# A change to a kernel

A Trainium2 kernel in raw Bass. Each change is traced through the code before it is run; then its result is given, and at the end why.

## The inputs

From the reference program:

~~~python
kernel_name = 'mk_adaln_attn_ffn_d2_seqx_r4_9964f8'
~~~

The reference program's inputs, by name, type and shape:

~~~text
x: float32 [2, 1024, 256]
cond_64: float32 [2, 64]
fside_16xSxS_0: float32 [16, 1024, 1024]
mask_BxS_bk0: bool [2, 1024]
mask_BxS_bf1: bool [2, 1024]
L0_cond_wt: float32 [8, 256]
L0_cond_wg: float32 [8, 64]
L0_cond_w_gate: float32 [8, 256, 128]
L0_cond_w_up: float32 [8, 256, 128]
L0_cond_w_down: float32 [8, 128, 256]
L0_cond_sw_gate: float32 [256, 256]
L0_cond_sw_up: float32 [256, 256]
L0_cond_sw_down: float32 [256, 256]
L0_attn_Wq: float32 [256, 256]
L0_attn_Wkv: float32 [256, 512]
L0_attn_Wo: float32 [256, 256]
L0_cond2_g_in: float32 [256]
L0_cond2_null_attn_bias: float32 [16]
L0_cond2_Wq: float32 [256, 1024]
L0_cond2_Wkv: float32 [256, 128]
L0_cond2_Wo: float32 [1024, 256]
L0_cond2_g_out: float32 [256]
L0_ffn_w1: float32 [1024, 256]
L0_ffn_conv_w: float32 [1024, 1, 3]
L0_ffn_conv_b: float32 [1024]
L0_ffn_w2: float32 [256, 1024]
L1_cond_g_norm: float32 [256]
L1_cond_Wq: float32 [256, 1024]
L1_cond_Wkv: float32 [256, 128]
L1_cond_q_scale: float32 [64]
L1_cond_k_scale: float32 [64]
L1_cond_null_attn_bias: float32 [16]
L1_cond_w0: float32 [1, 256]
L1_cond_b0: float32 [256]
L1_cond_g0: float32 [256]
L1_cond_w1: float32 [256, 256]
L1_cond_b1: float32 [256]
L1_cond_g1: float32 [256]
L1_cond_w2: float32 [256, 16]
L1_cond_b2: float32 [16]
L1_cond_Wout: float32 [1024, 256]
L1_cond_g_out: float32 [256]
L1_attn_Wq: float32 [256, 128]
L1_attn_Wk: float32 [256, 128]
L1_attn_Wv: float32 [256, 128]
L1_attn_Wo: float32 [128, 256]
L1_cond2_g_in: float32 [256]
L1_cond2_null_attn_bias: float32 [16]
L1_cond2_Wq: float32 [256, 1024]
L1_cond2_Wkv: float32 [256, 128]
L1_cond2_Wo: float32 [1024, 256]
L1_cond2_g_out: float32 [256]
L1_ffn_Wr: float32 [256, 8]
L1_ffn_W1: float32 [8, 256, 1024]
L1_ffn_b1: float32 [8, 1024]
L1_ffn_W2: float32 [8, 1024, 256]
L1_ffn_b2: float32 [8, 256]
~~~

## The kernel

This version passes the check below. Parts that the changes do not touch are left out, as marked.

~~~python
from contextlib import ExitStack, contextmanager
import numpy as np
import concourse.bass as bass
from concourse import mybir
F32 = mybir.dt.float32
BF16 = mybir.dt.bfloat16
U32 = mybir.dt.uint32
I32 = mybir.dt.int32
U8 = mybir.dt.uint8
F32R = mybir.dt.float32r
ALU = mybir.AluOpType
ACT = mybir.ActivationFunctionType
AX = mybir.AxisListType
P = 128
B, S, D = 2, 1024, 256
# ... lines 16 to 18 left out
GRP = 512
# ... lines 20 to 39 left out
def low(nc, out, whole, part):
    return nc.vector.tensor_tensor(r32(out), whole, part, ALU.subtract)
def hold(engine, taken):
    engine.sem_inc(taken, 1)
# ... lines 44 to 91 left out
    steps, rooted, normed, smooth, turned, freed = (m.sem(f"{name}_{s}") for s in
                                                    ("steps", "rooted", "normed", "smooth", "turned", "freed"))
# ... lines 94 to 135 left out
def stage_moe0(nc, m, d):
    E, HM, K, TS = 8, 128, 2, EXPERT_TILES
    NK = K * NT
    ROWS, STORES, LEAD = 6, 4, 2
# ... lines 140 to 176 left out
    before = m.sb("moe0_before", [P, P], BF16, r + 8864)
# ... lines 178 to 207 left out
    small, weights, shared_weights, turned, freed, g_wide, logits, steps, exped, made = (m.sem("moe0_" + s) for s in (
        "small_loaded", "weights_loaded", "shared_loaded", "turned", "freed", "g_wide", "logits", "steps", "exped", "made"))
# ... lines 210 to 216 left out
    stored = [m.sem(f"moe0_result_stored{i}") for i in range(STORES)]
# ... lines 218 to 222 left out
    with nc.Block() as block:
        @block.sync
        def _(sp):
# ... lines 226 to 233 left out
            for s in range(TS):
                sp.wait_ge(kept, s + 1)
                sp.dma_start(d["moe0_y"][s * P:(s + 1) * P, :], result[s % STORES][:, :]).then_inc(stored[s % STORES], 16)
            for i in range(STORES):
                sp.wait_ge(stored[i], 16 * len(range(i, TS, STORES)))
        @block.gpsimd
        def _(pool):
# ... lines 241 to 260 left out
            for i in range(STORES):
                pool.wait_ge(stored[i], 16 * len(range(i, TS, STORES)))
# ... lines 263 to 268 left out
        def _(pe):
# ... lines 270 to 279 left out
            def shared_up(n):
                for i in range(2):
                    for part in range(2):
                        for c in range(DC):
                            last = nc.tensor.matmul(m.S[i][:, part * GRP:(part + 1) * GRP], w_in[:, E + i, c, part, :],
# ... lines 285 to 368 left out
        def _(act_):
# ... lines 370 to 404 left out
            def keep(s):
                act_.wait_ge(down, s + 1)
                if s >= STORES:
                    act_.wait_ge(stored[s % STORES], 16 * (s // STORES))
# ... lines 409 to 532 left out
def plan(units, heads, per_head, ahead, first, last):
    R, U = heads * per_head, len(units)
    end = U if last or not ahead else U + 2
    steps, chunk = [], 0
    if not ahead:
        for r in range(R):
            steps += [("row", 0, r), ("exp", 0, r)]
    blocks_of = [q0 + per_head for _, q0 in units]
# ... lines 541 to 547 left out
    for n, blocks in enumerate(blocks_of):
# ... lines 549 to 556 left out
        for kb in range(blocks):
            late = []
            while placed < len(rows) and placed * span < (kb + 1) * len(rows):
                steps.append(("row", n + 1, rows[placed]))
# ... lines 561 to 567 left out
            if kb == 0:
                steps.append(("den", n))
# ... lines 570 to 580 left out
def first_steps(R):
    steps = [("proj", 0), ("halves", 0), ("proj", 1), ("halves", 1)]
    for r in range(R):
        steps += [("row", 0, r), ("exp", 0, r)]
    return steps
def stage_attention(nc, m, d, a):
    H, PH, U = a.heads, a.per_head, len(a.units)
    R, W = H * PH, P // H
    body, CH = plan(a.units, H, PH, a.ahead, not a.ahead, False)
    EX = 1 if a.ahead else 0
    UPI = U * (EX + R)
# ... lines 592 to 599 left out
    qk, added, exped, turned, by_a, by_d, null_arg, null_exp, den, inv, wide, spread, spread_sb, done, pick, pick_pool = (
        m.sem(f"{n_}_{s}") for s in ("qk", "added", "exped", "turned", "copied_act", "copied_dve", "null_arg",
                                     "null_exp", "den", "inv", "inv_wide", "spread", "spread_sb", "done", "pick", "pick_pool"))
    at = a.at
    Pr = []
    for i in range(2):
        Pr.append([])
        for r in range(R):
            L = max((q0 + r % PH + 1) * P for _, q0 in a.units[i::2])
# ... lines 609 to 620 left out
    def blk(n, r):
        h, s = divmod(r, PH)
        b, q0 = a.units[n % U]
        return h, b, q0 + s
    def use(it, n, k):
        if k < EX:
            at_ = n * (EX + R) - R if n else 0
        else:
            at_ = n * (EX + R) + EX + k
            if EX == 0 or n == U - 1 and isinstance(it, int) and it == a.iters - 1:
# ... lines 631 to 638 left out
    def whole(engine, run):
# ... lines 640 to 644 left out
        run(0, plan(a.units, H, PH, True, True, False)[0])
        with engine.Fori(1, a.iters - 1) as it:
            run(it, body)
        run(a.iters - 1, plan(a.units, H, PH, True, False, True)[0])
# ... lines 649 to 656 left out
    def live(n, kb):
        return max(0, kb - a.units[n % U][1])
# ... lines 659 to 662 left out
    with nc.Block() as block:
# ... lines 664 to 668 left out
        def _(pool):
            def run(it, steps):
# ... lines 671 to 674 left out
                for step in steps:
                    if step[0] == "proj" and a.pool_proj is not None:
                        a.pool_proj(pool, it, step[1])
                    if step[0] == "null":
                        if a.ahead:
                            a.pool_unit(pool, it, step[1], ("proj", U) in steps)
                    if step[0] == "den":
                        n = step[1]
                        pool.wait_ge(inv, it * U + n + 1)
                        if before(it, n):
                            pool.wait_ge(spread, it * U + n - 1)
# ... lines 686 to 690 left out
                if not a.ahead:
                    pool.wait_ge(done, (it + 1) * U)
# ... lines 693 to 696 left out
        def _(pe):
            def attend(it, n, kb, c):
                b, q0 = a.units[n % U]
                copied(pe, it, c)
                if kb == 0 and before(it, n):
                    pe.wait_ge(done, it * U + n - 1)
# ... lines 703 to 707 left out
                if kb == q0 + PH - 1:
                    pe.wait_ge(wide, it * U + n + 1)
# ... lines 710 to 713 left out
            def run(it, steps):
                if not a.ahead:
                    a.tensor_first(pe, it)
                for step in steps:
                    if step[0] == "proj":
                        a.tensor_proj(pe, it, step[1])
                    elif step[0] == "row":
# ... lines 721 to 733 left out
                    elif step[0] == "chunk":
                        _, n, kb, c = step
                        if kb == 0:
                            pe.wait_ge(exped, it * U * R + (n + 1) * R)
# ... lines 738 to 744 left out
                    elif step[0] == "attend":
                        attend(it, *step[1:])
                if not a.ahead:
                    pe.wait_ge(done, (it + 1) * U)
            whole(pe, run)
        @block.scalar
        def _(act):
            def run(it, steps):
                if not a.ahead:
                    a.scalar_first(act, it)
                for step in steps:
# ... lines 756 to 766 left out
                    elif step[0] == "chunk" and by_act[step[3]]:
# ... lines 768 to 771 left out
                    elif step[0] == "null" and a.null:
                        n = step[1]
                        act.wait_ge(null_arg, it * U + n + 1)
                        nc.scalar.activation(nulle[n % 2][:, :], nulla[n % 2][:, :], ACT.Exp).then_inc(null_exp, 1)
                    elif step[0] == "fin":
                        n = step[1]
                        act.wait_ge(spread, it * U + n + 1)
                        if n >= 1 or before(it, 0):
                            act.wait_ge(done, it * U + n)
# ... lines 781 to 783 left out
        def _(dve):
            def run(it, steps):
                if not a.ahead:
                    a.vector_first(dve, it)
                for step in steps:
                    if step[0] == "proj":
                        a.vector_proj(dve, it, step[1])
                    if step[0] == "row":
# ... lines 792 to 803 left out
                    elif step[0] == "chunk" and not by_act[step[3]]:
# ... lines 805 to 808 left out
                    elif step[0] == "null" and a.null:
# ... lines 810 to 814 left out
                    elif step[0] == "den":
                        n = step[1]
                        total = rsum[n % 2]
                        dve.wait_ge(exped, it * U * R + (n + 1) * R)
                        if a.null:
                            dve.wait_ge(null_exp, it * U + n + 1)
                            nc.vector.tensor_tensor(dn[n % 2][:, :], rsum[n % 2][:, :], nulle[n % 2][:, :],
                                                    ALU.add).then_inc(den, 1)
                            dve.wait_ge(den, it * U + n + 1)
                            total = dn[n % 2]
                        if before(it, n):
                            dve.wait_ge(wide, it * U + n - 1)
                        nc.vector.reciprocal(rinv[n % 2][:, :], total[:, :]).then_inc(inv, 1)
                    elif step[0] == "out":
                        n = step[1]
                        b, q0 = a.units[n % U]
                        dve.wait_ge(spread_sb, it * U + n + 1)
                        nc.vector.tensor_tensor(a.output(it + n // U, b, q0), m.O[n % 2][:, 0:PH * P], RS[:, :],
                                                ALU.mult).then_inc(done, 1)
            whole(dve, run)
def stage_project_norm(nc, m, name, proj, src, dst, xt, g_row, g_ready, at, also=None, more=None):
    k = norm_buffers(m, at, name)
    k.nmean = m.sb(name + "_nmean", [P, NT], F32, at + NORM_BYTES)
    rowed, rowed_sb, ready, taken, stats, averaged, varied, rooted, inverted, shifted, centred, normed, turned, freed = (
        m.sem(f"{name}_{s}") for s in ("row", "row_sb", "ready", "taken", "stats", "averaged", "varied", "rooted", "inverted",
                                       "shifted", "centred", "normed", "turned", "freed"))
    finished, per_tile = (normed, 1) if more is None else (more.finished, more.per_tile)
    with nc.Block() as block:
# ... lines 843 to 847 left out
        def _(pe):
            def turn(g):
# ... lines 850 to 857 left out
            if proj is not None:
                pe.wait_ge(*proj.loaded)
                n = proj.n_chunks
                if proj.row is not None:
                    for c in range(n):
                        last = nc.tensor.matmul(m.O[0][:, 0:D], proj.row.nv_wide[:, :], proj.w[:, c, :], start=(c == 0), stop=(c == n - 1))
                    last.then_inc(rowed, 1)
                for t in range(NT):
                    if t >= 4:
                        pe.wait_ge(taken, t - 3)
# ... lines 868 to 873 left out
                    if t in (9, 13):
                        turn((t - 9) // 4)
            for g in range(2 if proj is not None else 0, NG):
                turn(g)
        @block.vector
        def _(dve):
            def close(g):
                tiles = slice(4 * g, 4 * g + 4)
                dve.wait_ge(rooted, g + 1)
                nc.vector.reciprocal(k.rstd[:, tiles], k.std[:, tiles]).then_inc(inverted, 1)
                dve.wait_ge(inverted, g + 1)
                nc.vector.scalar_tensor_tensor(k.nmean[:, tiles], k.mv[:, tiles, 0], -1.0, k.rstd[:, tiles],
                                               ALU.mult, ALU.mult).then_inc(shifted, 1)
            def weigh(t):
                dve.wait_ge(centred, t + 1)
                nc.vector.tensor_tensor(dst[:, t, :], dst[:, t, :], g_row[:, :], ALU.mult).then_inc(normed, 1)
            def finish(t):
                g = t // 4 - 1
                if t % 4 == 0:
                    close(g)
                elif t % 4 < 3:
                    weigh(4 * g + 2 * (t % 4) - 2)
                    weigh(4 * g + 2 * (t % 4) - 1)
                elif more is not None:
                    dve.wait_ge(normed, 4 * g + 4)
                    more.group(dve, g)
            if proj is not None and proj.row is not None:
                dve.wait_ge(rowed, 1)
                nc.vector.tensor_copy(proj.row.out[:, :], m.O[0][:, 0:D]).then_inc(rowed_sb, 1)
                dve.wait_ge(rowed_sb, 1)
            for t in range(NT):
                if proj is not None:
                    dve.wait_ge(ready, t + 1)
                    nc.vector.tensor_tensor(src[:, t, :], m.SH[t % 4][:, 0:D],
                                            proj.row.out[:, :] if proj.row is not None else src[:, t, :], ALU.add).then_inc(taken, 1)
                    dve.wait_ge(taken, t + 1)
                nc.vector.bn_stats(k.bn[:, t, :], src[:, t, :]).then_inc(stats, 1)
                dve.wait_ge(stats, t + 1)
                nc.vector.bn_aggr(k.mv[:, t, :], k.bn[:, t, :]).then_inc(averaged, 1)
                if t == 0:
                    dve.wait_ge(*g_ready)
                if t >= 4:
                    finish(t)
                if t % 4 == 3:
                    dve.wait_ge(averaged, t + 1)
                    nc.vector.tensor_scalar(k.std[:, t - 3:t + 1], k.mv[:, t - 3:t + 1, 1], EPS, None, ALU.add).then_inc(varied, 1)
                if more is not None:
                    more.vector(dve, t)
            for t in range(NT, NT + 4):
                finish(t)
        @block.scalar
        def _(act):
            def keep(g):
                for c in range(DC):
                    act.wait_ge(turned, DC * g + c + 1)
                    nc.scalar.copy(xt[:, c, g * GRP:(g + 1) * GRP], m.T[c][:, :]).then_inc(freed, 1)
            for g in range(NG):
                tiles = slice(4 * g, 4 * g + 4)
                if g >= 2:
                    keep(g - 2)
                act.wait_ge(varied, g + 1)
                nc.scalar.activation(k.std[:, tiles], k.std[:, tiles], ACT.Sqrt).then_inc(rooted, 1)
                act.wait_ge(shifted, g + 1)
                for t in range(4 * g, 4 * g + 4):
                    nc.scalar.activation(dst[:, t, :], src[:, t, :], ACT.Identity, bias=k.nmean[:, t:t + 1],
                                         scale=k.rstd[:, t:t + 1]).then_inc(centred, 1)
            keep(NG - 2)
            keep(NG - 1)
def causal_units(per_head):
    return [(b, q0) for b in range(B) for q0 in range(0, QB, per_head)]
def attn0_order(units):
    area = QB * (QB + 1) // 2
    steps, late, waiting = [], [], None
    def maxima(u):
        jobs, turn = [], None
        for qb in range(QB):
            for first in (range(0, 4, 2) if qb < 4 else range(4)):
                jobs.append(("max", u, qb, first))
                if turn is not None and len(jobs) == turn:
                    jobs.append(("turn", u, 0))
            if qb == 3:
                turn = len(jobs) + 3
# ... lines 956 to 972 stand in the diff
                for step in due:
                    steps.append(step)
                    if step[0] == "den":
                        late.append(("spread", step[1]))
                if waiting is not None:
                    steps.append(("attend",) + waiting)
                    if waiting[2] == 4 * waiting[1] + 3:
                        steps.append(("save", 2 * waiting[0] + waiting[1]))
                        late.append(("den", 2 * waiting[0] + waiting[1]))
                waiting = (u, G, kb)
        steps += queue
    last = 2 * units - 1
    return steps + [("attend",) + waiting] + late + [("save", last), ("den", last), ("spread", last)]
def stage_attn0(nc, m, d):
    H, G4, HD, W, VS = 16, 4, 16, 32, 20
    IT, U = H // G4, H // G4 * B
    at = m.R
    VA = m.sb("attn0_va", [P, NT, H * VS + W - VS], F32, at)
    at += 21248
    QS = [m.sb(f"attn0_q{i}", [P, 2, G4, GRP], F32, at + i * 16384) for i in range(3)]
    at += 3 * 16384
    KS = [m.sb(f"attn0_k{i}", [P, G4, S], F32, at + i * 16384) for i in range(3)]
    at += 3 * 16384
    PT = [m.sb(f"attn0_pt{i}", [P, G4, GRP], F32, at + i * 8192) for i in range(3)]
    cut = [m.sb(f"attn0_cut{i}", [P, 2, GRP], F32, at + i * 4096) for i in range(6)]
    at += 3 * 8192
    OS = [m.sb(f"attn0_sums{i}", [P, GRP], F32, at + i * 2048) for i in range(2)]
    wq = m.sb("attn0_wq", [P, DC, D], F32, at)
    wk = m.sb("attn0_wk", [P, DC, D], F32, at + 2048)
    wv = m.sb("attn0_wv", [P, DC, D], F32, at + 4096)
    at += 4096
    RB = [m.sb(f"attn0_rb{i}", [P, 4, P], F32, at + i * 2048) for i in range(2)]
    at += 4096
    causal = m.sb("attn0_causal", [P, P], F32, at)
    mask = m.sb("attn0_mask", [P, P], F32, at + 512)
    unit = m.sb("attn0_unit", [P, P], F32, at + 1024)
    at += 1536
    m_high = [m.sb(f"attn0_max_high{i}", [16, P], F32, at + i * 512) for i in range(2)]
    m_low = [m.sb(f"attn0_max_low{i}", [16, P], F32, at + 1024 + i * 512) for i in range(2)]
    at += 2048
    mx = [m.sb(f"attn0_max{i}", [P, 16], F32, at + i * 64) for i in range(2)]
    rinv = [m.sb(f"attn0_rinv{i}", [P, 16], F32, at + 128 + i * 64) for i in range(2)]
    OT = m.attn0_out
    w_loaded, turned, freed, projected, halved, halves_taken, valued, v_taken, padded, cleared, constants, masked = (
        m.sem("attn0_" + s) for s in ("w_loaded", "turned", "freed", "projected", "halved", "halves_taken", "valued", "v_taken",
                                      "padded", "cleared", "constants", "masked"))
    stored = [m.sem(f"attn0_stored{i}") for i in range(6)]
    stacked = [m.sem(f"attn0_stacked{i}") for i in range(3)]
    made, used, max_cut, scored, exped, attended, saved, inverted, widened, normed = (
        m.sem("attn0_" + s) for s in ("slot_made", "slot_used", "max_cut", "scored", "exped", "attended", "sums_saved",
                                      "inverted", "widened", "normed"))
    max_rows = [m.sem(f"attn0_max_rows{i}") for i in range(2)]
    steps = attn0_order(U)
    slots = [s for s in steps if s[0] in ("max", "turn", "den", "spread")]
    slot_of = {s: i for i, s in enumerate(slots)}
    score_of = {s: i for i, s in enumerate(s for s in steps if s[0] == "scores")}
    chunk_of = {s[1:]: i for i, s in enumerate(s for s in steps if s[0] == "attend")}
    r = lambda x: x.bitcast(F32R)
    def live(G, kb):
        return max(0, kb - 4 * G) * P
    def maxima_until(u, G):
        return 1 + max(i for s, i in slot_of.items() if s[0] == "max" and s[1] == u and s[2] // 4 == G)
    with nc.Block() as block:
        @block.sync
        def _(sp):
            for w, src in ((wq, d["L0_attn_Wq"]), (wk, d["L0_attn_Wkv"][:, 0:D]), (wv, d["L0_attn_Wkv"][:, D:2 * D])):
                sp.dma_start(w[:, :, :], src.rearrange("(c p) n -> p c n", p=P)).then_inc(w_loaded, 16)
            sp.dma_start(m.attn0_wo[:, :, :], d["attn0_wo"].rearrange("(c p) n -> p c n", p=P)).then_inc(m.attn0_wo_loaded, 16)
            def store(j):
                c, g, which = j // 8, j % 8 // 2, j % 2
                sp.wait_ge(halved, 2 * (j + 1))
                dst = (d["attn0_q"], d["attn0_k"])[which][:, c * P:(c + 1) * P, g * GRP:(g + 1) * GRP]
                sp.dma_start(dst.rearrange("a p n -> p a n"), cut[j % 6][:, :, :]).then_inc(stored[j % 6], 16)
            def load(u):
                it, b, i = u // B, u % B, u % 3
                if u >= 3:
                    sp.wait_ge(scored, score_of[("scores", u - 3, 1, QB - 1, G4 - 1)] + 1)
                    sp.dma_start((QS[i][HD * 4:HD * 4 + 2, :, :, :]), (QS[i][HD * 4 + 2:HD * 4 + 4, :, :, :])).then_inc(stacked[i], 16)
                rows = slice(it * G4 * HD, (it + 1) * G4 * HD)
                for p in range(4):
                    part = slice(p * HD, (p + 1) * HD)
                    q = d["attn0_q"][p // 2, rows, b * S:(b + 1) * S]
                    k = d["attn0_k"][p % 2, rows, b * S:(b + 1) * S]
                    for G in range(2):
                        sp.dma_start((QS[i][part, G, :, :]), (q.rearrange("(h p) (g n) -> g p h n", p=HD, n=GRP)[G])).then_inc(stacked[i], 16)
                    sp.dma_start((KS[i][part, :, :]), (k.rearrange("(h p) n -> p h n", p=HD))).then_inc(stacked[i], 16)
# ... lines 1059 to 1069 stand in the diff
            load(0)
            for j in range(8, 16):
                store(j)
# ... lines 1073 to 1084 stand in the diff
        def _(pool):
            nc.gpsimd.memset(causal[:, :], 0.0).then_inc(masked, 1)
            pool.wait_ge(masked, 1)
            nc.gpsimd.affine_select(out=causal[:, :], in_=causal[:, :], compare_op=ALU.is_ge, fill=FAR,
                                    base=0, pattern=[[-1, P]], channel_multiplier=1).then_inc(masked, 1)
            heads = VA[:, :, 0:H * VS].rearrange("p t (h w) -> p t h w", w=VS)
            nc.gpsimd.memset(heads[:, :, :, HD:HD + 1], 1.0).then_inc(padded, 1)
            nc.gpsimd.memset(heads[:, :, :, HD + 1:VS], 0.0).then_inc(padded, 1)
            nc.gpsimd.memset(VA[:, :, H * VS:], 0.0).then_inc(padded, 1)
            pool.wait_ge(padded, 3)
            for i in range(3):
                nc.gpsimd.memset(QS[i][64:P, :, :, :], 0.0).then_inc(cleared, 1)
                nc.gpsimd.memset(KS[i][64:P, :, :], 0.0).then_inc(cleared, 1)
            pool.wait_ge(cleared, 6)
            for i in range(3):
# ... lines 1100 to 1106 stand in the diff
                        pool.wait_ge(made, slot_of[("spread", gi - 2)] + 1)
                    nc.gpsimd.tensor_copy(RB[gi % 2][:, :, :].rearrange("p b (h w) -> p b h w", w=W),
                                          rinv[gi % 2][:, :].rearrange("p (b h) -> p b h", h=G4).unsqueeze(3)
                                          .broadcast_to([P, 4, G4, W])).then_inc(widened, 1)
        @block.tensor
        def _(pe):
            def project(j):
                c, g, which = j // 8, j % 8 // 2, j % 2
                if j >= 4:
                    pe.wait_ge(halves_taken, j - 3)
                for k in range(DC):
                    last = nc.tensor.matmul(m.SH[j % 4][:, :], (wq, wk)[which][:, k, c * P:(c + 1) * P],
                                            m.XT[:, k, g * GRP:(g + 1) * GRP], start=(k == 0), stop=(k == DC - 1))
                last.then_inc(projected, 1)
            turn_tensor(nc, pe, m, m.Y, turned, freed)
            pe.wait_ge(freed, DC * NG)
            pe.wait_ge(w_loaded, 48)
            for j in range(8):
                project(j)
            for t in range(NT):
                if t >= 2:
                    pe.wait_ge(v_taken, t - 1)
                for k in range(DC):
                    last = nc.tensor.matmul(m.O[t % 2][:, 0:D], m.XT[:, k, t * P:(t + 1) * P], wv[:, k, :],
                                            start=(k == 0), stop=(k == DC - 1))
                last.then_inc(valued, 1)
            for j in range(8, 16):
                project(j)
            pe.wait_ge(halves_taken, 16)
            pe.wait_ge(v_taken, NT)
            pe.wait_ge(padded, 3)
            pe.wait_ge(cleared, 9)
            pe.wait_ge(constants, 2)
            def slot(step):
                k = slot_of[step]
                if k >= 2:
                    pe.wait_ge(used, k - 1)
                return m.S[k % 2]
            for step in steps:
                if step[0] == "max":
                    _, u, qb, first = step
                    if qb == 0 and first == 0:
                        pe.wait_ge(stacked[u % 3], 16 * (12 * (u // 3 + 1) + u // 3))
                    out, L = slot(step), (qb + 1) * P
                    for h in range(first, first + (2 if qb < 4 else 1)):
                        queries = r(QS[u % 3][:, qb // 4, h, qb % 4 * P:(qb % 4 + 1) * P])
                        at_ = (h - first) * GRP
                        for lo in range(0, L, GRP):
                            hi = min(lo + GRP, L)
                            nc.tensor.matmul(out[:, at_ + lo:at_ + hi], queries, r(KS[u % 3][:, h, lo:hi]),
                                             start=True, stop=(hi < L))
                        last = nc.tensor.matmul(out[:, at_ + L - P:at_ + L], r(unit[:, :]), r(mask[:, :]), start=False, stop=True)
                    last.then_inc(made, 1)
                elif step[0] == "turn":
                    _, u, G = step
                    out = slot(step)
                    pe.wait_ge(used, maxima_until(u, G))
                    nc.tensor.transpose(out[0:16, 0:P], mx[G][:, :], m.ident[:, :]).then_inc(made, 1)
                elif step[0] == "scores":
                    _, u, G, kb, h = step
                    i, s0 = score_of[step], live(G, kb)
                    if kb == 0 and h == 0:
                        pe.wait_ge(max_rows[G], 32 * (u + 1))
                    if i >= 2:
                        pe.wait_ge(exped, i - 1)
                    out = m.T[i % 2]
                    last = nc.tensor.matmul(out[:, s0:GRP], r(KS[u % 3][:, h, kb * P:(kb + 1) * P]), r(QS[u % 3][:, G, h, s0:GRP]),
                                            start=True, stop=(kb < 4 * G))
                    if kb >= 4 * G:
                        last = nc.tensor.matmul(out[:, s0:s0 + P], r(mask[:, :]), r(unit[:, :]), start=False, stop=True)
                    last.then_inc(scored, 1)
                elif step[0] == "attend":
                    _, u, G, kb = step
                    i, s0, gi = chunk_of[step[1:]], live(G, kb), 2 * u + G
                    pe.wait_ge(exped, G4 * (i + 1))
                    if kb == 0 and gi >= 2:
                        pe.wait_ge(saved, gi - 1)
                    for h in range(G4):
                        col = (u // B * G4 + h) * VS
                        last = nc.tensor.matmul(m.O[gi % 2][h * W:(h + 1) * W, s0:GRP], VA[:, u % B * QB + kb, col:col + W],
                                                PT[i % 3][:, h, s0:GRP], start=(kb == 0), stop=(kb == 4 * G + 3))
                    last.then_inc(attended, 1)
                elif step[0] == "den":
# ... lines 1190 to 1196 left out
                elif step[0] == "spread":
# ... lines 1198 to 1204 left out
        def _(act):
            turn_scalar(nc, act, m, m.XT, turned, freed)
            for step in steps:
# ... lines 1208 to 1214 left out
                elif step[0] == "save":
# ... lines 1216 to 1222 left out
        def _(dve):
# ... lines 1224 to 1226 left out
            def halve(j):
                whole, parts = m.SH[j % 4][:, :], cut[j % 6]
                dve.wait_ge(projected, j + 1)
                if j >= 6:
                    dve.wait_ge(stored[j % 6], 16 * (j // 6))
# ... lines 1232 to 1250 left out
            for step in steps:
                if step[0] not in ("max", "turn", "den", "spread"):
# ... lines 1253 to 1256 left out
                if step[0] == "max":
                    _, u, qb, first = step
                    L, col = (qb + 1) * P, first * 4 + qb % 4
                    if first == 0 and qb % 4 == 0 and u >= 1:
                        dve.wait_ge(made, slot_of[("turn", u - 1, qb // 4)] + 1)
# ... lines 1262 to 1266 left out
                elif step[0] == "turn":
                    _, u, G = step
                    if u >= 1:
                        dve.wait_ge(max_rows[G], 32 * u)
                    nc.vector.tensor_scalar(r(m_high[G][:, :]), src[0:16, 0:P], -1.0, None, ALU.mult).then_inc(max_cut, 1)
                    dve.wait_ge(max_cut, 2 * (2 * u + G) + 1)
                    nc.vector.scalar_tensor_tensor(r(m_low[G][:, :]), src[0:16, 0:P], -1.0, m_high[G][:, :],
                                                   ALU.mult, ALU.subtract).then_inc(max_cut, 1)
                    dve.wait_ge(max_cut, 2 * (2 * u + G) + 2)
                    hold(nc.vector, used)
                elif step[0] == "den":
# ... lines 1278 to 1283 left out
                elif step[0] == "spread":
# ... lines 1285 to 1291 left out
HEADS, HD = 16, 64
PAIRS = HEADS // 2
SIDE_AT = [sum((q + 1) * P for q in range(qb)) for qb in range(QB + 1)]
MQA_UNITS = [(pair, b, q0) for pair in range(PAIRS) for b in range(B) for q0 in range(0, QB, 2)]
# ... lines 1296 to 1304 left out
    for u, (_, _, q0) in enumerate(MQA_UNITS):
# ... lines 1306 to 1315 left out
def mqa_order():
    places, need = mqa_ring()
    rows = [(u, r) for u in range(len(MQA_UNITS)) for r in range(4)]
    steps, spreads, waiting = [], [], []
    ahead, finished, chunk, n_groups = 0, -1, 0, 0
    def place(limit, most):
        nonlocal ahead
        exps = []
        while rows and len(exps) < most and need[rows[0]] <= finished:
# ... lines 1325 to 1328 left out
            steps.append(("row",) + rows[0])
# ... lines 1330 to 1338 left out
    for u, (_, _, q0) in enumerate(MQA_UNITS):
        for g in range(0, q0 + 2, 2):
            if g == 0:
                steps.append(("null", u))
            for kb in (g, g + 1):
                steps.append(("turn", u, kb, chunk))
# ... lines 1345 to 1347 left out
            if g == 0:
                steps.append(("den", u))
# ... lines 1350 to 1355 left out
            while len(waiting) > 4:
# ... lines 1357 to 1362 left out
def stage_mqa_queries(nc, m, d, name, q):
    Q1, K1, KW, K2, V, W0, SA, null_t, nk = q.Q1, q.K1, q.KW, q.K2, q.V, q.W0, q.SA, q.null_t, q.nk
    cut, wkv, wq_all, wn, nv, nv_row, nv_wide, NB, mask = q.cut, q.wkv, q.wq_all, q.wn, q.nv, q.nv_row, q.nv_wide, q.NB, q.mask
    stored, loaded, load_queries = q.stored, q.loaded, q.load_queries
# ... lines 1367 to 1374 left out
    with nc.Block() as block:
        @block.sync
        def _(sp):
            first = {7: 0, 11: 2}
            for j in range(JOBS):
                pair, g = divmod(j, NG)
                sp.wait_ge(q_low, j + 1)
                sp.dma_start(d["mqa_q"][:, pair * P:(pair + 1) * P, g * GRP:(g + 1) * GRP].rearrange("a p n -> p a n"),
                             cut[j % Q_CUTS][:, :, :]).then_inc(stored[j % Q_CUTS], 16)
# ... lines 1384 to 1434 left out
        def _(act):
# ... lines 1436 to 1439 left out
            def cut_high(j, whole):
                if j >= Q_CUTS:
                    act.wait_ge(stored[j % Q_CUTS], 16 * (j // Q_CUTS))
# ... lines 1443 to 1487 left out
def stage_mqa_cosine(nc, m, d, name, q):
# ... lines 1489 to 1513 left out
    with nc.Block() as block:
        @block.sync
        def _(sp):
            sp.dma_start(nb_row[:, :], q.null_bias.rearrange("(a n) -> a n", a=1).broadcast_to([P, HEADS])).then_inc(nb_loaded, 16)
            for t in range(NT):
                i = t % len(cut)
                sp.wait_ge(lows, t + 1)
                for which in range(2):
                    sp.dma_start(d["mqa_q"][which, :, t * P:(t + 1) * P].rearrange("(a p) n -> p a n", p=P),
                                 cut[i][:, which, :, :]).then_inc(q.stored[i], 16)
# ... lines 1524 to 1590 left out
        def _(act):
# ... lines 1592 to 1600 left out
            def cut_high(t):
                act.wait_ge(turned, t + 1)
                if t >= len(cut):
                    act.wait_ge(q.stored[t % len(cut)], 32 * (t // len(cut)))
# ... lines 1605 to 1633 left out
        def _(dve):
# ... lines 1635 to 1672 left out
            def cut_low(t):
                dve.wait_ge(highs, t + 1)
                part = lambda which: cut[t % len(cut)][:, which, :, :].rearrange("p a n -> p (a n)")
                low(nc, part(1), m.T2[:, :], part(0)).then_inc(lows, 1)
# ... lines 1677 to 1702 left out
def stage_mqa(nc, m, d, name, w, cosine):
    T = 2 * P
# ... lines 1705 to 1740 left out
    stored = [m.sem(f"{name}_q_stored{i}") for i in range(n_cuts)]
# ... lines 1742 to 1758 left out
    def load_queries(sp, u):
        pair, b, q0 = MQA_UNITS[u]
        t0, i = b * S + q0 * P, u % Q_SLOTS
        if cosine:
            for t in (t0 // P, t0 // P + 1):
                sp.wait_ge(stored[t % n_cuts], 32 * (t // n_cuts + 1))
        else:
            j = pair * NG + t0 // GRP
            sp.wait_ge(stored[j % n_cuts], 16 * (j // n_cuts + 1))
        part = [d["mqa_q"][which, pair * P:(pair + 1) * P, t0:t0 + T].rearrange("(h p) n -> p h n", p=HD) for which in range(2)]
        sp.dma_start(Q1[i][0:HD, :, :], part[0]).then_inc(q_in[i], 16)
        sp.dma_start(Q2[i][0:HD, :, :], part[1]).then_inc(q_in[i], 16)
        sp.dma_start(Q2[i][HD:P, :, :], part[0]).then_inc(q_in[i], 16)
    n_loads = [0]
    def loads(sp, ready=None):
# ... lines 1774 to 1776 left out
        row = lambda v: v.rearrange("(a n) -> a n", a=1)
        column = lambda v: v.rearrange("(n a) -> n a", a=1)
        sp.dma_start(g_in[:, :], row(w.g_in).broadcast_to([P, D])).then_inc(g_loaded, 16)
        load(g_out[:, :], row(w.g_out).broadcast_to([P, D]))
# ... lines 1781 to 1788 left out
        if cosine:
# ... lines 1790 to 1792 left out
            load(ks_row[:, :], row(w.k_scale).broadcast_to([P, HD]))
            load(qs_row[:, :], row(w.q_scale).broadcast_to([P, HD]))
# ... lines 1795 to 1821 left out
    q.stored = stored
# ... lines 1823 to 1847 left out
    a.stored = stored
# ... lines 1849 to 1856 left out
    proj, row = Parts(), Parts()
    row.nv_wide = nv_wide
    row.out = m.sb(name + "_null_row", [P, D], F32, loop_at + 20480)
    proj.n_chunks, proj.w, proj.heads, proj.row, proj.loaded = PAIRS, a.w_out, m.OT, row, (wo_loaded, 16)
    stage_project_norm(nc, m, name + "_post", proj, m.Y, m.Y, m.XT, g_out, (loaded, 16), loop_at + 21504,
                       also=w.prefetch, more=w.more)
def stage_mqa_loop(nc, m, d, name, cosine, a):
    U = len(MQA_UNITS)
    steps = mqa_order()
# ... lines 1866 to 1868 left out
    slots = [s for s in steps if s[0] in ("turn", "spread")]
    slot_of = {s: i for i, s in enumerate(slots)}
    row_of = {s[1:]: i for i, s in enumerate(s for s in steps if s[0] == "row")}
    chunks = sum(q0 + 2 for _, _, q0 in MQA_UNITS)
    last_chunk = [sum(q0 + 2 for _, _, q0 in MQA_UNITS[:u + 1]) for u in range(U)]
    at = a.loop_at
    places, _ = mqa_ring()
# ... lines 1876 to 1883 left out
    qk, added, exped, turned, by_act, by_dve, attended, null_arg, null_exp, den, inv, wide, spread, spread_sb, done = (
        m.sem(f"{name}_{s}") for s in ("qk", "added", "exped", "turned", "copied_act", "copied_dve", "attended", "null_arg",
                                       "null_exp", "den", "inv", "inv_wide", "spread", "spread_sb", "done"))
# ... lines 1887 to 1898 left out
    def slot_free(pe, step):
        k = slot_of[step] - TN
        if k >= 0 and slots[k][0] == "turn":
            copied(pe, slots[k][3])
        elif k >= 0:
# ... lines 1904 to 1908 left out
        _, u, kb, c = step
# ... lines 1910 to 1914 left out
    with nc.Block() as block:
        @block.sync
        def _(sp):
            if cosine:
                for i in range(a.n_cuts):
                    sp.wait_ge(a.stored[i], 32 * (NT // a.n_cuts))
                a.load_toep(sp, 0)
                a.load_toep(sp, 1)
            for u, (pair, b, q0) in enumerate(MQA_UNITS):
                n = u % PAIR_UNITS
                sp.wait_ge(added, 4 * (u + 1))
                if u + Q_SLOTS < U:
# ... lines 1927 to 1931 left out
            sp.wait_ge(turned, last_chunk[U - 2])
            a.load_out(sp)
        @block.gpsimd
        def _(pool):
# ... lines 1936 to 1946 left out
            for step in steps:
                if step[0] == "row" and step[2] == 0 and not cosine:
# ... lines 1949 to 1953 left out
                if step[0] == "den":
# ... lines 1955 to 1962 left out
        def _(pe):
            c32 = lambda x: x.bitcast(F32R)
            for step in steps:
                if step[0] == "row":
# ... lines 1967 to 1982 left out
                elif step[0] == "turn":
# ... lines 1984 to 1991 left out
                elif step[0] == "attend":
# ... lines 1993 to 2003 left out
                elif step[0] == "spread":
# ... lines 2005 to 2011 left out
        def _(act):
            for step in steps:
# ... lines 2014 to 2019 left out
                elif step[0] == "turn" and on_act(step[3]):
# ... lines 2021 to 2023 left out
                elif step[0] == "null":
# ... lines 2025 to 2027 left out
                elif step[0] == "spread":
# ... lines 2029 to 2034 left out
        def _(dve):
            for step in steps:
                if step[0] == "row":
# ... lines 2038 to 2052 left out
                elif step[0] == "turn" and not on_act(step[3]):
# ... lines 2054 to 2056 left out
                elif step[0] == "null":
# ... lines 2058 to 2065 left out
                elif step[0] == "den":
# ... lines 2067 to 2069 left out
                    nc.vector.tensor_tensor(dn[u % SMALL][:, :], rsum[u % SMALL][:, :], nulle[u % SMALL][:, :], ALU.add).then_inc(den, 1)
                    dve.wait_ge(den, u + 1)
# ... lines 2072 to 2074 left out
                elif step[0] == "out":
                    u = step[1]
                    pair, b, q0 = MQA_UNITS[u]
                    if u == 0 and not cosine:
                        for i in range(Q_CUTS):
                            dve.wait_ge(a.stored[i], 16 * (PAIRS * NG // Q_CUTS))
# ... lines 2081 to 2085 left out
def stage_cond2_0(nc, m, d):
# ... lines 2087 to 2095 left out
    w.front.n_chunks, w.front.w, w.front.heads, w.front.row, w.front.loaded = 4, m.attn0_wo, m.attn0_out, None, (m.attn0_wo_loaded, 16)
# ... lines 2097 to 2100 left out
def stage_cond2_1(nc, m, d):
# ... lines 2102 to 2110 left out
    w.front.n_chunks, w.front.w, w.front.heads, w.front.row, w.front.loaded = 1, m.attn1_wo, m.OT, None, (m.attn1_loaded, 64)
# ... lines 2112 to 2118 left out
def ffn0_parts(nc, m, d):
# ... lines 2120 to 2146 left out
    def round_weights(dve, j, part):
        w, q = ((w1, p.w1q), (w2, p.w2q))[j]
        if part == 0:
            nc.vector.tensor_scalar(wr[j][:, :], w[:, :, :].rearrange("p a b -> p (a b)"), wscale[:, j:j + 1], ROUND,
                                    ALU.mult, ALU.add).then_inc(rounding, 1)
        elif part == 1:
# ... lines 2153 to 2157 left out
    def vector(dve, t):
# ... lines 2159 to 2161 left out
        elif t == 2:
            nc.vector.tensor_reduce(wsum[:, 1:2], w2[:, :, :], AX.XY, ALU.add, apply_absolute_value=True).then_inc(weighed, 1)
        elif t == 5:
# ... lines 2165 to 2169 left out
        elif 8 <= t <= 14 and t != 11:
# ... lines 2171 to 2199 left out
    G = m.sb("ffn0_g", [P, FC, B * S], F32, r)
# ... lines 2201 to 2380 left out
def stage_distance(nc, m, d, also):
# ... lines 2382 to 2396 left out
    with nc.Block() as block:
        @block.sync
        def _(sp):
            row = lambda v: v.rearrange("(a n) -> a n", a=1).broadcast_to([P, D])
            for dst, src in ((w0, d["L1_cond_w0"].rearrange("a n -> (a n)")), (b0, d["L1_cond_b0"]), (g0, d["L1_cond_g0"]),
                             (b1, d["L1_cond_b1"]), (g1, d["L1_cond_g1"])):
                sp.dma_start(dst[:, :], row(src)).then_inc(loaded, 16)
# ... lines 2404 to 2436 left out
    headed, headed_sb, stored = m.sem("dist_headed"), m.sem("dist_headed_sb"), m.sem("dist_stored")
    with nc.Block() as block:
# ... lines 2439 to 2452 left out
        def _(sp):
            sp.wait_ge(headed_sb, S // GRP)
            sp.dma_start(d["distance"], out[:, :]).then_inc(stored, 16)
            sp.wait_ge(stored, 16)
# ... lines 2457 to 2475 left out
def stage_attn1(nc, m, d):
# ... lines 2477 to 2486 left out
    with nc.Block() as block:
# ... lines 2488 to 2494 left out
        def _(pe):
            pe.wait_ge(m.attn1_loaded, 64)
            for j in range(2 * NG):
                g, w, taken = j // 2, (wq, wk)[j % 2], (q_taken, k_taken)[j % 2]
                if j >= 4:
                    pe.wait_ge(taken, j // 2 - 1)
# ... lines 2501 to 2530 left out
    a.units = causal_units(2)
# ... lines 2532 to 2554 left out
def stage_moe1(nc, m, d):
# ... lines 2556 to 2587 left out
    before = m.sb("moe1_before", [P, P], BF16, r)
# ... lines 2589 to 2599 left out
    GATHERS, STORES = 4, 4
# ... lines 2601 to 2613 left out
    small, made, steps, exped, turned, freed, lined, lined_sb, logits, hots, ranked, spotted, sorted_, listed, x_stored = (
        m.sem("moe1_" + s) for s in ("small", "made", "steps", "exped", "turned", "freed", "logit_rows", "logit_rows_sb", "logits",
                                     "hots", "ranked", "spotted", "sorted", "listed", "x_stored"))
# ... lines 2617 to 2933 left out
    m.S = [psum(f"ps_s{i}", [P, 1024]) for i in range(2)]
# ... lines 2935 to 2969 left out
def scratch(nc, d):
# ... lines 2971 to 2975 left out
    d["mqa_q"] = nc.dram_tensor("mqa_q_halves", [2, HEADS * HD, B * S], F32, kind="Internal").ap()
# ... lines 2977 to 3000 left out
~~~

## The check

Each version is built for the chip and then run in the instruction-level simulator with its race detector on. The run must end, and the outputs must be finite and agree with the reference within bounds. A version can fail by a data race, a semaphore race, a deadlock, NaN or inf, wrong values, a read of memory that it has not written, or a refusal by the build. The simulator fills memory that was never written with NaN and refuses most reads of bytes that still belong to an earlier tile.

## Change 1, to the kernel above

~~~diff
--- before.py
+++ after.py
@@ -956,17 +956,22 @@
         return jobs + [("turn", u, 1)]
     def share(job):
         return 0 if job[0] == "turn" else (job[2] + 1) * (2 if job[2] < 4 else 1)
-    steps += maxima(0)
+    first_unit = maxima(0)
+    upper = [job for job in first_unit if job[:3] == ("turn", 0, 1) or (job[0] == "max" and job[2] >= 4)]
+    steps += [job for job in first_unit if job not in upper]
     for u in range(units):
-        queue = maxima(u + 1) if u + 1 < units else []
-        given = taken = 0
+        queue = upper if u == 0 else maxima(u + 1) if u + 1 < units else []
+        given, taken, pace = 0, 0, 1.1 if u else 2.8
         for G in range(2):
+            if u == 0 and G == 1:
+                steps += queue
+                queue, given, taken, pace = maxima(1), 0, 0, 1.5
             for kb in range(4 * G + 4):
                 live = min(4, 4 * G + 4 - kb)
                 for h in range(4):
                     steps.append(("scores", u, G, kb, h))
                     given += live
-                    while h and queue and taken < 1.1 * given:
+                    while h and queue and taken < pace * given:
                         taken += share(queue[0])
                         steps.append(queue.pop(0))
                 due, late = late, []
@@ -1059,11 +1064,6 @@
             def store_done(upto):
                 for i in range(6):
                     sp.wait_ge(stored[i], 16 * len(range(i, upto, 6)))
-            def max_row(u, G):
-                sp.wait_ge(max_cut, 2 * (2 * u + G + 1))
-                for row, part in ((HD * 4, m_high), (HD * 4 + 1, m_low)):
-                    sp.dma_start((QS[u % 3][row:row + 1, G, :, :].rearrange("p h (b q) -> p (h b) q", q=P)),
-                                 part[G][:, :]).then_inc(max_rows[G], 16)
             for j in range(8):
                 store(j)
             store_done(8)
@@ -1073,12 +1073,7 @@
             load(1)
             store_done(16)
             load(2)
-            max_row(0, 0)
-            max_row(0, 1)
             for u in range(U):
-                if u + 1 < U:
-                    max_row(u + 1, 0)
-                    max_row(u + 1, 1)
                 if u + 3 < U:
                     load(u + 3)
         @block.gpsimd
@@ -1100,7 +1095,14 @@
                 nc.gpsimd.memset(KS[i][64:66, :, :], 1.0).then_inc(cleared, 1)
             pool.wait_ge(cleared, 9)
             for step in steps:
-                if step[0] == "den":
+                if step[0] == "turn":
+                    _, u, G = step
+                    pool.wait_ge(max_cut, 2 * (2 * u + G + 1))
+                    pool.wait_ge(stacked[u % 3], 16 * (12 * (u // 3 + 1) + u // 3))
+                    for row, part in ((HD * 4, m_high), (HD * 4 + 1, m_low)):
+                        nc.gpsimd.dma_start((QS[u % 3][row:row + 1, G, :, :].rearrange("p h (b q) -> p (h b) q", q=P)),
+                                            part[G][:, :]).then_inc(max_rows[G], 16)
+                elif step[0] == "den":
                     gi = step[1]
                     pool.wait_ge(inverted, gi + 1)
                     if gi >= 2:
~~~

### Trace

1. The diff, in order.
- `attn0_order`: unit 0's maxima are split into lower jobs (qb<4 and turn(0,0)) and `upper` jobs (qb>=4 and turn(0,1)). `upper` is queued under the G=0 scores, and maxima(1) under the G=1 scores, at paces 2.8 and 1.5. This moves entries of `slots`, so it touches `made`, `used`, the PSUM `m.S` slots and `mx[G]`.
- `max_row` is removed from SP, along with its wait on `max_cut` and its two DMAs from `m_high`/`m_low` into rows 64 and 65 of `QS`, which increment `max_rows`.
- The calls `max_row(0, 0)` and `max_row(0, 1)`, which stood after `store_done(16)` and `load(2)`, are removed, as are the per-unit calls.
- Pool gains a "turn" branch that waits on `max_cut` and `stacked`, then issues the same two DMAs.

2. Order for unit 0. The lower jobs are two for each of qb 0 to 3, giving slots 0 to 7, then turn(0,0) as slot 8. `maxima_until(0,0)` is 8, and `used` can reach 8 before the turn. `upper` has 16 jobs of total share 4*(5+6+7+8)=104. G=0 gives 4*(4+3+2+1)=40 of `given`, and 2.8*40=112 covers it. Anything left is flushed by `steps += queue` before scores(0,1), so turn(0,1) precedes its consumer.

3. Order for unit 1 and later. maxima(1) has share 40+104=144. G=1 gives 4*26=104, and 1.5*104=156. The trailing `steps += queue` flushes any remainder. At u=1 the queue is maxima(2), and at the last unit it is empty. Turns therefore appear as (0,0),(0,1),(1,0),(1,1) and so on, which matches the counts `2 * (2 * u + G) + 1` and `+ 2`. No job is lost or repeated.

4. Is `mx` overwritten too soon? For u=1, qb=0 the DVE waits on `made` for turn(0,0), and for qb=4 on turn(0,1). Both turns precede those jobs in the new order. `dve.wait_ge(max_rows[G], 32 * u)` guards the reuse of `m_high[G]`, and the DMAs' full counts of 16+16 per unit meet it.

5. Can Pool's in-order queue close a cycle? Pool at turn(u,G) needs the DVE's two cuts, which need PE's transpose, and all of these follow `steps`. Its `stacked[u % 3]` threshold is 12 DMAs per load plus one clear for each reload: 192 for u=0, and 16*(24+1)=400 for u=3. PE already waited for the same value at the unit's first max. `load(3)` waits for the last score of unit 0, while max(3) first appears during unit 2. There is no cycle.

6. Do the new DMAs collide on QS rows 64 and 65? The matmuls for group G that need zeros there end before turn(u,G), through `used`. The other group's slice is separate. The initial memsets are covered by `pool.wait_ge(cleared, 9)`. At u=3 the clearing DMA on SP follows `scored` of unit 0, whose scores waited on `max_rows`, and Pool waits for its completion in `stacked`. SBUF to SBUF without a cast is legal on the Pool queue.

7. What did the removed SP position order besides `max_rows`? Before, SP ran stores 8 to 15, `load(1)`, `store_done(16)`, `load(2)`, and only then `max_row(0, 0)`. The first scores wait on `max_rows[0] >= 32`, so every score, and every exp behind it, came after all 16 stores had finished reading `cut`. Does that matter for memory? `PT[i]` is allocated at `at + i * 8192` and `cut[i]` at `at + i * 4096`, from the same `at`. The six 4096-byte `cut` buffers occupy exactly the three 8192-byte PT buffers: PT[0] is cut[0] and cut[1], PT[1] is cut[2] and cut[3], PT[2] is cut[4] and cut[5].

8. The last users of `cut` are the stores: j=12 reads cut[0], 13 cut[1], 14 cut[2], 15 cut[3], 10 cut[4], 11 cut[5]. `halve(j)` waits on `stored[j % 6] >= 16 * (j // 6)`. For j=12 that is 32, covering stores 0 and 6, and for j=15 it covers store 9. So DVE waits cover stores up to 9, and stores 10 to 15 complete only under `store_done(16)` on SP.

9. The path to the first exp in the new version: PE waits `halves_taken` 16, `v_taken`, `padded`, `cleared`, `constants` and `stacked[0]` 192. The halves are then written, but nothing says the DMAs have read them. `stacked[0]` belongs to `load(0)`, issued after `store_done(8)` and before store(8), so it says nothing about stores 12 to 15. Pool's new waits are `max_cut` 2 and the same `stacked[0]`. PE then passes `max_rows[0] >= 32` and issues scores(0,0,0,0), and ACT's exp for chunk 0 fills PT[0], head 0, which is the first half of cut[0]. Store(12) may still be reading it into `attn0_q` or `attn0_k`.

10. Could another edge cover it? `stacked[1]` is waited only at max(1,...), which now begins in G=1 of unit 0, after these exps. `load(1)` is issued before `store_done(16)`. `load(2)` does follow `store_done(16)`, but unit 2 is far later. ACT's exp lines 1208-1214 are left out, so a `stored` wait there cannot be excluded. The passing version did not need one, and the diff adds none.

11. Other overlaps: `OS` and `RB` lie over wq, wk and wv. Their last readers are PE projections, ordered by `halves_taken` 16 and `v_taken` before the scores. These close without SP.

12. Forecast: counts, slots and the Pool DMAs hold, and no deadlock is expected. The fault is the lost ordering between the `cut` stores 10 to 15 and the exps into PT on the same bytes, a write by ACT against a DMA read. The race detector should report it at the first PT writes. Wrong halves in DRAM would need the DMA to be late, so that comes second.

Verdict before the run: it fails with a data race (chance of passing: 8 in 100).

### Result

The version failed with a data race.

~~~text
RaceCondition: Single-core race (core 0)
WRITE(attn0_pt0_3375) without proper synchronization with prior op READ(attn0_cut0_3378) that updates attn0_stored0 to 48, but this WRITE only waited on attn0_stored0 >= 32 since its last clear or decrement (3 increments before that are not counted). The prior op is SDMA packets on HWDGE queue of SP (qSPDynamicHW) engines 0,1,2,3,4,5,6,7,8,9,10,11,12,13,14,15 (#101 on engine 0).
Prior Instruction I-3452 :  SP DMACopy wait:S[attn0_halved]>=26 out=[dt.float32@attn0_q_halves_set+263168:[[2048, 128], [524288, 2], [1, 512]]] in=[dt.float32@attn0_cut0_3378_set:[[1024, 128], [512, 2], [1, 512]]] queue=qSPDynamicHW mode=Copy oob_is_err=True cce_op=AluOpType.bypass single_packet=False ant_dge_precooked=True  update:S[attn0_stored0]+=16
Current Instruction I-6457 : ACT Activation wait:S[attn0_scored]>=1 out=[dt.float32@attn0_pt0_3375_set:[[2048, 128], [1, 512]]] in=[dt.float32@ps_t_set:[[1024, 128], [1, 512]], 0, 1, 0] func=ActivationFunctionType.Exp  update:S[attn0_exped]++1
~~~

## Trying a fix

Steps 7 to 9 found it: attn0_pt0 lies over attn0_cut0; I-3452 is store(12), raising attn0_stored0 to 48, while exp I-6457 is covered only to 32. Pool, now feeding max_rows, must wait for all sixteen stores; there PE's maxima need not wait.

~~~diff
--- before.py
+++ after.py
@@ -1095,4 +1095,6 @@
                 nc.gpsimd.memset(KS[i][64:66, :, :], 1.0).then_inc(cleared, 1)
             pool.wait_ge(cleared, 9)
+            for i in range(6):
+                pool.wait_ge(stored[i], 16 * len(range(i, 16, 6)))
             for step in steps:
                 if step[0] == "turn":
~~~

Pool now waits for 48 on stored 0 to 3 and 32 on stored 4 and 5, exactly the totals of sixteen stores. Its row DMAs raise max_rows, which PE needs before the first scores, and every exp follows. The stores depend on projections and halves, not on Pool's turns, so no cycle appears. The remaining risk is a fault in the new slot order or left-out lines that this race hid. Chance of passing: 88 in 100.

The patched version passed the check.

The run confirms the loop of `stored` waits on Pool and shows no second fault; the patched version was not run on a chip. It cures the fault and keeps the new step order and Pool's row DMAs. It gives up overlap: the first exp into `PT[0]` also waits for the stores of the other `cut` buffers, as before the change. "Pool ... must wait" is too strong: PE could wait before its first scores instead.

## Why change 1 failed

A compute engine's write over bytes that an earlier DMA reads must be ordered after that DMA's completion. The message and the overlay in the code show that this order was missing. Before the change, SP's `store_done(16)` stood ahead of `max_row(0, 0)`, and each exp inherited it through the scores' wait on `max_rows`. A chip can be harmed too: a late store could put exp values into the halves in DRAM. That harm was not run.

The trace in hindsight. The forecast of the failing run was right. Step 7 decided it, by asking what the removed SP position ordered besides `max_rows`; steps 8 and 9 named the store, the covered count and the first exp, and all three hold.

The shares 104 and 144, the products 112 and 156, and the `stacked` values 192 and 400 hold on recounting. Two statements are off. Step 2 gives `upper` 16 jobs, but it holds 16 maxima and turn(0,1), 17 in all; the turn's share is 0, so the total stands. Step 10 says that `stacked[1]` is waited on only at max(1,...), but Pool waits on it too, at turn(1,0), and units 4 and 7 use it again. All of these come after the first exps, so the argument stands.

Step 10 left open a `stored` wait in the left-out exp lines. The message settles that: nothing ordered the exp after the last count. The pass of the patched version supports steps 2 to 6 in the simulator.

To carry over. When a DMA moves from one queue to another, list every completion wait that stood before it on the old queue, and check whether later readers or writers of the bytes concerned, overlaid buffers included, relied on one of them through the moved DMA's semaphore.
